# A change to a kernel

A Trainium2 kernel in raw Bass for eight cores. Each change is traced through the code before it is run; then its result is given, and at the end why.

## The kernel

This version passes the check below. Parts that the changes do not touch are left out, as marked.

~~~python
from contextlib import ExitStack
import concourse.bass as bass
from concourse import mybir
ALU = mybir.AluOpType
ACT = mybir.ActivationFunctionType
AX = mybir.AxisListType
F32 = mybir.dt.float32
F32R = mybir.dt.float32r
BF16 = mybir.dt.bfloat16
I32 = mybir.dt.int32
EPS = 1e-5
MASKED = -1e30
CORES = 8
P = 128
def decoder_layer(nc, x, mask, ctx_t, ctx_k, pq, pk, pv, po, wq, bq_t, wk_t, bk_t, wv_t, bv_t, wo, bo, gamma, beta,
                  w_gate_t, w_up_t, w_down_t, out):
    SQ, D = x.shape
    SK = ctx_t.shape[1]
    HV = pv.shape[1]
    DK = 64
    H = HV // DK
    NP = H // 2
    KT = -(-SK // P)
    KL = SK - (KT - 1) * P
    FT = KT - 1
    SKP = SK + SK % 2
    BANK = 512
    CUTS = (0, BANK, 2 * BANK, 2 * BANK + (SK - 2 * BANK) // 4 * 2, SK)
    CH = len(CUTS) - 1
    HID = w_gate_t.shape[1]
    HT = HID // P
    TEMP = 1.0 / float(DK) ** 0.5
    SHARP = float(DK) ** 0.5
    GROUPS = H // 4
    with ExitStack() as ctx:
        def sb(name, shape, dt=F32):
            return ctx.enter_context(nc.sbuf_tensor(name, shape, dt))
        def pb(name, shape):
            return ctx.enter_context(nc.psum_tensor(name, shape, F32))
        def sem(name):
            return ctx.enter_context(nc.semaphore(name))
        w_pq, w_pk, w_pv = sb("w_pq", [P, HV]), sb("w_pk", [P, HV]), sb("w_pv", [P, HV])
        w_po = sb("w_po", [P, NP, D])
        w_wq = sb("w_wq", [P, HV])
        w_wk = sb("w_wk", [P, NP, D])
        w_wv = sb("w_wv", [P, NP, D])
        w_wo = sb("w_wo", [P, NP, D])
        bq_c, bk_c, bv_c = sb("bq_c", [P, NP]), sb("bk_c", [P, NP]), sb("bv_c", [P, NP])
# ... lines 49 to 52 left out
        ctx_raw = sb("ctx_raw", [P, SKP])
        keys_raw = sb("keys_raw", [P, KT, D])
        ident = sb("ident", [P, P])
# ... lines 56 to 59 left out
        bk_heads, bq_heads = sb("bk_heads", [P, NP, 2]), sb("bq_heads", [P, 2])
# ... lines 61 to 63 left out
        w_vo = sb("w_vo", [P, H, D])
        gate_w, up_w = sb("gate_w", [P, HID]), sb("up_w", [P, HID])
        down_w = sb("down_w", [P, HT, D])
        ctx_hi, ctx_lo = sb("ctx_hi", [P, SKP], F32R), sb("ctx_lo", [P, SKP], F32R)
        keys_hi, keys_lo = sb("keys_hi", [P, KT, D], F32R), sb("keys_lo", [P, KT, D], F32R)
        x_in = sb("x_in", [P, 2, D])
# ... lines 70 to 80 left out
        head_ones = sb("head_ones", [P, 2])
        qs = sb("qs", [P, NP, P])
        q_c = sb("q_c", [P, NP, P])
        qf_hi, qf_lo = sb("qf_hi", [P, H, P], F32R), sb("qf_lo", [P, H, P], F32R)
        t_bk, t_bk8 = sb("t_bk", [P, H]), sb("t_bk8", [P, H])
        mx, mx3, nb, ebias = sb("mx", [P, H, CH]), sb("mx3", [P, H]), sb("nb", [P, H]), sb("ebias", [P, H])
        spare = sb("spare", [P, 1])
        sums, sum1, rsum = sb("sums", [P, H, CH]), sb("sum1", [P, H]), sb("rsum", [P, H])
# ... lines 89 to 95 stand in the diff
        o_self_t = probs[:, 1, 0:HV].rearrange("p (c n) -> p c n", c=NP)
        ps_s = pb("ps_s", [P, 4, 512])
        ps_t = [pb("ps_t0", [P, 512]), pb("ps_t1", [P, 512])]
        ps_zy = pb("ps_zy", [P, 2, 512])
        ps_z, ps_y = ps_zy[:, 0, :], ps_zy[:, 1, :]
        x_got, mask_got = sem("x_got"), sem("mask_got")
        pq_got, pk_got, pv_got, po_got = sem("pq_got"), sem("pk_got"), sem("pv_got"), sem("po_got")
        wq_got, wk_got, wv_got, wo_got = sem("wq_got"), sem("wk_got"), sem("wv_got"), sem("wo_got")
        ctx_got, keys_got = sem("ctx_got"), sem("keys_got")
        bias_got, rows_got, ffn_got = sem("bias_got"), sem("rows_got"), sem("ffn_got")
# ... lines 106 to 112 stand in the diff
        var_done, rstd_done = sem("var_done"), sem("rstd_done")
        xn0_done, xt0_mm, warm_done, xt0_dve = sem("xn0_done"), sem("xt0_mm"), sem("warm_done"), sem("xt0_dve")
        xn_done, xt_mm, xt_cp = sem("xn_done"), sem("xt_mm"), sem("xt_cp")
        qs_mm, ks_mm, qs_done, ks_done = sem("qs_mm"), sem("ks_mm"), sem("qs_done"), sem("ks_done")
# ... lines 117 to 124 stand in the diff
        g1_done = sem("g1_done")
        t_mm, t_done = sem("t_mm"), sem("t_done")
        qf_mm, qfhi_done, qflo_done = sem("qf_mm"), sem("qfhi_done"), sem("qflo_done")
        s_mm, ebias_done, exp_done = sem("s_mm"), sem("ebias_done"), sem("exp_done")
        pt_mm, pthi_done, ptlo_done = sem("pt_mm"), sem("pthi_done"), sem("ptlo_done")
        av_mm, z_cp, zlast_cp, y_mm, y_added = (sem(n) for n in ("av_mm", "z_cp", "zlast_cp", "y_mm", "y_added"))
# ... lines 131 to 136 stand in the diff
        QF_PARTS = [(0, 0, 1), (1, 0, 1), (0, 1, 3), (1, 1, 3), (0, 4, 4), (1, 4, 4)]
        def qf_bank(part):
            return ps_t[part][:, :] if part < 2 else ps_zy[:, part % 2, :]
        def qf_part(part):
            a, p0, n = QF_PARTS[part]
            src = qf_bank(part)[:, 0:n * P].rearrange("p (c n) -> p c n", n=P)
            heads = slice(2 * p0 + a, 2 * (p0 + n - 1) + a + 1, 2)
            return src, qf_hi[:, heads, :], qf_lo[:, heads, :]
        def qf_parts_for(h):
            return max(i + 1 for i, (a, p0, n) in enumerate(QF_PARTS) if a == h % 2 and p0 <= h // 2 < p0 + n)
        def logit_bank(g):
# ... lines 148 to 155 stand in the diff
        def vo_bank(n, a):
            return (ps_s[:, a, :], ps_zy[:, a, :])[n]
        def y_last(a):
# ... lines 159 to 168 stand in the diff
        def group_tiles(g):
            return range(4 * g, min(4 * g + 4, KT))
        def tile_keys(i):
            return P if i < FT else KL
        def turned_group(u, g):
            j, a, n = u // 2, u % 2, tile_keys(4 * g)
            tiles = slice(group_tiles(g).start, group_tiles(g).stop)
# ... lines 176 to 180 left out
        def _(sp):
            def load(s, dst, src):
                sp.dma_start(dst, src).then_inc(s, 16)
            load(x_got, x_in[:, :, :], x.rearrange("(t p) d -> p t d", p=P))
# ... lines 185 to 195 stand in the diff
            load(wo_got, w_wo[:, :, :], wo.rearrange("(c p) d -> p c d", p=P))
            load(wk_got, w_wk[:, :, :], wk_t)
            load(keys_got, keys_raw[:, 0:FT, :], ctx_k[0:FT * P].rearrange("(i p) d -> p i d", p=P))
            load(keys_got, keys_raw[0:KL, FT, :], ctx_k[FT * P:SK])
# ... lines 200 to 209 left out
        def _(pool):
            steps = [0]
            def then(ins):
                steps[0] += 1
                ins.then_inc(pool_step, 1)
                pool.wait_ge(pool_step, steps[0])
# ... lines 216 to 231 left out
            then(pool.memset(bq_heads[:, :], 0.0))
            pool.memset(ctx_raw[:, SK:SKP], 0.0).then_inc(pad_done, 1)
            pool.wait_ge(pad_done, 1)
            inverse_root(0, 2)
# ... lines 236 to 252 stand in the diff
                cols = slice(CUTS[k], CUTS[k + 1] if k < CH - 1 else SKP)
                pool.tensor_tensor(ctx_lo[:, cols], ctx_raw[:, cols], ctx_hi[:, cols].bitcast(F32),
                                   ALU.subtract).then_inc(ctx_split, 1)
                pool.wait_ge(ctx_split, k + 1)
            own_products(0)
            pool.wait_ge(ctxhi_done, 1)
            context_rest(0)
            context_rest(1)
# ... lines 261 to 266 stand in the diff
                pool.wait_ge(keyshi_done, k + 1)
                pool.tensor_tensor(keys_lo[0:rows, tiles, :], keys_raw[0:rows, tiles, :],
                                   keys_hi[0:rows, tiles, :].bitcast(F32), ALU.subtract).then_inc(keys_split, 1)
                pool.wait_ge(keys_split, k + 1)
            then(pool.memset(ones[:, :], 1.0))
            pool.wait_ge(wo_got, 16)
# ... lines 273 to 275 left out
            while half:
                ins = pool.tensor_tensor(bv_wo[:, 0:half, :], bv_wo[:, 0:half, :], bv_wo[:, half:2 * half, :], ALU.add)
# ... lines 278 to 281 left out
            pool.wait_ge(bv_done, 1)
            pool.wait_ge(ffn_got, 48)
            for k, (scaled, whole) in enumerate(((gate_w[:, :], gate_int[:, :]), (up_w[:, :], up_int[:, :]),
# ... lines 285 to 290 stand in the diff
        @block.tensor
        def _(pe):
            def fold_values(first, last):
                for p in range(first, last):
                    for a in range(2):
                        rows = slice(a * DK, (a + 1) * DK)
                        mm = pe.matmul(vo_bank(p // 4, a)[:, p % 4 * P:(p % 4 + 1) * P], w_wv[rows, p, :],
                                       w_wo[rows, p, :], start=True, stop=True)
                    mm.then_inc(fold_mm, 1)
# ... lines 300 to 306 left out
            def stay_warm(n, bank):
                for _k in range(n):
                    pe.matmul(bank[:, 0:P], warm[:, :], warm[:, :], start=True, stop=True)
# ... lines 310 to 319 left out
            def self_q(n):
                for p in range(4 * n, 4 * n + 4):
                    mm = pe.matmul(ps_t[n][:, (p % 4) * P:(p % 4 + 1) * P], w_pq[:, p * P:(p + 1) * P], xt0[:, 0:P],
                                   start=True, stop=True)
                mm.then_inc(qs_mm, 1)
            def self_k(n):
                for p in range(2 * n, 2 * n + 2):
                    dst, cols = ps_s[:, n, (p % 2) * SQ:(p % 2 + 1) * SQ], slice(p * P, (p + 1) * P)
                    mm = pe.matmul(dst, w_pk[:, cols], xt0[:, :], start=True, stop=True)
                mm.then_inc(ks_mm, 1)
            def logits(g):
                banks = logit_bank(g)
                for j in range(2):
                    p = 2 * g + j
                    for a in range(2):
                        rows = slice(a * DK, (a + 1) * DK)
                        mm = pe.matmul(banks[:, a, j, :], qs[rows, p, :], ks[rows, p, :], start=False, stop=(j == 1))
                        if j == 1:
                            mm.then_inc(logit_mm, 1)
            def masks(g):
                for a in range(2):
                    mask_logits(logit_bank(g)[:, a])
            def diagonal(k):
# ... lines 343 to 349 stand in the diff
                pe.wait_ge(qs_done, n + 1)
                pe.matmul(ps_t[n][:, :], xt0[:, 0:P], w_pv[:, n * BANK:(n + 1) * BANK], start=True,
                          stop=True).then_inc(vs_mm, 1)
# ... lines 353 to 413 stand in the diff
            pe.wait_ge(bk_done, 1)
            for a in range(2):
# ... lines 416 to 443 stand in the diff
                                   start=True, stop=True)
                mm.then_inc(t_mm, 1)
            def scores(u, c):
# ... lines 447 to 459 stand in the diff
                pe.wait_ge(exp_done, CH * u + chunks_for(g))
                if TG * u + g >= 2:
                    pe.wait_ge(ptlo_done, TG * u + g - 1)
                for i in group_tiles(g):
                    n = tile_keys(i)
                    mm = pe.transpose(ps_t[g % 2][0:n, (i % 4) * P:(i % 4 + 1) * P], probs[:, u % 2, i * P:i * P + n],
                                      ident[:, :])
                mm.then_inc(pt_mm, 1)
            def context_sum(j, s, z, first, last):
# ... lines 469 to 472 left out
                return pe.matmul(z, c[0:n, i, :], pt[0:n, j % 2, i, :, :].rearrange("p a n -> p (a n)"),
                                 start=first, stop=last)
            def weigh(j, first, last):
# ... lines 476 to 483 stand in the diff
                if first < last == AV_STEPS:
                    pe.wait_ge(ptlo_done, TG * (2 * j + 2))
                for s in range(first, last):
                    mm = context_sum(j, s, ps_z[:, 0:2 * P], s == 0, s == AV_STEPS - 1)
                    if s == AV_STEPS - 1:
                        mm.then_inc(av_mm, 1)
            def project(j):
# ... lines 491 to 493 left out
                for a in range(2):
                    mm = pe.matmul(ps_y[:, a * P:(a + 1) * P], z_sb[:, j % 2, a, :], w_vo[:, 2 * j + a, :],
                                   start=True, stop=True)
                mm.then_inc(y_mm, 1)
            AV_STEPS = 3 * KT
# ... lines 499 to 550 stand in the diff
                    some(2)
                    turn(u, 3)
                    some(3)
                else:
                    some(0)
                    turn(u, 0)
                    some(1)
# ... lines 558 to 560 left out
                    last = NP - 1
# ... lines 562 to 599 left out
        def _(act):
# ... lines 601 to 611 left out
            def exp_self(g, i):
                act.wait_ge(nmax_done, 2 * g + i // 2 + 1)
                logit = logit_bank(g)[:, i // 2, i % 2, :]
                act.activation(logit, logit, ACT.Exp, bias=nmx[:, 4 * g + i:4 * g + i + 1],
                               accum_out=sums_s[:, 4 * g + i:4 * g + i + 1]).then_inc(es_done, 1)
            def exp_diagonal(k):
                heads = slice(k * H // 2, (k + 1) * H // 2)
                act.wait_ge(gap_done, k + 1)
                act.activation(e_diag[:, heads], gap[:, heads], ACT.Exp).then_inc(ediag_done, 1)
            act.wait_ge(xt0_mm, 2)
# ... lines 622 to 642 stand in the diff
            def cross_bias(p, src):
                act.activation(q_c[:, p, :], src, ACT.Identity, bias=bq_c[:, p:p + 1]).then_inc(qc_act, 1)
            def round_queries(part):
                act.wait_ge(qf_mm, part + 1)
                src, hi, _lo = qf_part(part)
                if part < 2:
                    act.activation(hi, src, ACT.Identity, bias=kq_bias[:, part:part + 1]).then_inc(qfhi_done, 1)
                else:
                    act.activation(hi, src, ACT.Copy).then_inc(qfhi_done, 1)
            act.wait_ge(wqk_cp, 1)
            round_queries(0)
# ... lines 654 to 665 stand in the diff
                    if u >= 2:
                        act.wait_ge(pt_mm, TG * (u - 1))
                w = chunk_width(c)
# ... lines 669 to 671 left out
            def round_turned(u, g):
                j, a = u // 2, u % 2
                act.wait_ge(pt_mm, TG * u + g + 1)
                if g == 0 and a == 0 and j >= 2:
                    act.wait_ge(av_mm, j - 1)
                src, hi, _lo = turned_group(u, g)
                act.activation(hi, src, ACT.Copy).then_inc(pthi_done, 1)
            def copy_z(j):
                act.wait_ge(av_mm, j + 1)
                if j >= 2:
                    act.wait_ge(y_mm, j - 1)
# ... lines 683 to 706 stand in the diff
            act.activation(spare[:, :], spare[:, :], ACT.Silu).then_inc(spare_done, 1)
            act.wait_ge(xt2_mm, 1)
            act.activation(xt2[:, :], ps_t[0][:, 0:P], ACT.Copy).then_inc(xt2_cp, 1)
# ... lines 710 to 717 left out
        def _(dve):
            steps = [0]
            def mark(ins):
                steps[0] += 1
                ins.then_inc(dve_step, 1)
                return steps[0]
            def then(ins):
                dve.wait_ge(dve_step, mark(ins))
# ... lines 726 to 745 left out
            def keep_k(n):
                dve.wait_ge(ks_mm, n + 1)
                dve.tensor_copy(ks[:, 2 * n:2 * n + 2, :],
                                ps_s[:, n, :].rearrange("p (c n) -> p c n", n=SQ)).then_inc(ks_done, 1)
            def maxima_self(g, a):
                dve.wait_ge(logit_mm, 2 * g + a + 1)
                cols = slice(4 * g + 2 * a, 4 * g + 2 * a + 2)
                dve.tensor_reduce(nmx[:, cols], logit_bank(g)[:, a], AX.X, ALU.max, negate=True).then_inc(nmax_done, 1)
            def diagonal_gap(k):
                heads = slice(k * H // 2, (k + 1) * H // 2)
# ... lines 756 to 762 stand in the diff
                dve.wait_ge(es_done, heads.stop)
                inverted = mark(dve.reciprocal(rsum_s[:, heads], sums_s[:, heads]))
                dve.wait_ge(ediag_done, heads.start // 8 + 1)
                dve.wait_ge(dve_step, inverted)
                then(dve.tensor_tensor(w_diag[:, heads], e_diag[:, heads], rsum_s[:, heads], ALU.mult))
            def weigh_values(heads):
                n, first = heads.stop - heads.start, heads.start % 8 * DK
                dve.wait_ge(vs_mm, heads.start // 8 + 1)
                dve.tensor_tensor(o_self[:, heads.start * DK:heads.stop * DK].rearrange("p (h k) -> p h k", k=DK),
                                  ps_t[heads.start // 8][:, first:first + n * DK].rearrange("p (h k) -> p h k", k=DK),
                                  w_diag[:, heads].unsqueeze(2).broadcast_to([P, n, DK]), ALU.mult).then_inc(os_done, 1)
            def copy_turned(n, first, last):
                dve.wait_ge(ot_mm, n)
                dve.tensor_copy(o_self_t[:, first:last, :],
# ... lines 777 to 813 stand in the diff
            rest_summed = []
            def centre_rest():
                dve.wait_ge(dve_step, rest_summed[0])
# ... lines 817 to 839 left out
            def copy_share(k, first, last, bank):
                dve.wait_ge(t_mm, k + 1)
                heads = slice(2 * first, 2 * last)
                share = bank[:, 0:2 * (last - first)]
                dve.tensor_copy(t_bk[:, heads], share)
                dve.tensor_scalar(t_bk8[:, heads], share, TEMP, None, ALU.mult).then_inc(t_done, 1)
            def maximum(u, c):
                dve.wait_ge(s_mm, CH * u + (FIRST_ORDER.index(c) if u == 0 else c) + 1)
                return dve.tensor_reduce(mx[:, u, c:c + 1], ps_s[:, c, 0:chunk_width(c)], AX.X, ALU.max)
            def first_maxima(u):
                return dve.tensor_reduce(mx3[:, u:u + 1], mx[:, u, 0:CH - 1], AX.X, ALU.max)
            def exp_bias(u):
# ... lines 852 to 862 stand in the diff
                                       ALU.add))
                dve.tensor_scalar(ebias[:, u:u + 1], nb[:, u:u + 1], -TEMP, t_bk8[:, u:u + 1], ALU.mult,
                                  ALU.add).then_inc(ebias_done, 1)
            def rest_turned(u, g):
# ... lines 867 to 870 left out
                src, hi, lo = turned_group(u, g)
                dve.tensor_tensor(lo, src, hi.bitcast(F32), ALU.subtract).then_inc(ptlo_done, 1)
            def sum_weights(j):
                dve.wait_ge(exp_done, CH * (2 * j + 2))
                heads = slice(2 * j, 2 * j + 2)
                return dve.tensor_reduce(sum1[:, heads], sums[:, heads, :], AX.X, ALU.add)
            def inverse_weights(j):
                heads = slice(2 * j, 2 * j + 2)
                return dve.reciprocal(rsum[:, heads], sum1[:, heads])
            def add_head(j, a):
                dve.wait_ge(y_mm, j + 1 if j < NP - 1 else j + 1 + a)
                return dve.scalar_tensor_tensor(out=y[:, :],
                                                in0=ps_y[:, a * P:(a + 1) * P] if j < NP - 1 else y_last(a),
                                                scalar=rsum[:, 2 * j + a:2 * j + a + 1], in1=y[:, :],
                                                op0=ALU.mult, op1=ALU.add)
            query_rest(0)
# ... lines 887 to 906 stand in the diff
                    maximum(u + 1, 1)
                rest_turned(u, 0)
                if more:
# ... lines 910 to 921 stand in the diff
                    centre_rest()
                if j >= 0 and u % 2 == 0:
                    dve.wait_ge(dve_step, inverted)
                    added = mark(add_head(j, 0))
# ... lines 926 to 932 stand in the diff
            summed = [mark(sum_weights(j)) for j in (NP - 2, NP - 1)]
            dve.wait_ge(dve_step, summed[-1])
            inverted = [mark(inverse_weights(j)) for j in (NP - 2, NP - 1)]
            dve.wait_ge(dve_step, inverted[-1])
# ... lines 937 to 978 left out
    rows = x.shape[1] // 2
# ... lines 980 to 983 left out
    heads = a["L0_attn_P_q"].shape[0]
# ... lines 985 to 1006 left out
    for core in range(CORES):
# ... lines 1008 to 1028 left out
~~~

## The check

Each version is built for the chip and then run in the instruction-level simulator with its race detector on. The run must end, and the outputs must be finite and agree with the reference within bounds. A version can fail by a data race, a semaphore race, a deadlock, NaN or inf, wrong values, a read of memory that it has not written, or a refusal by the build. The simulator fills memory that was never written with NaN and refuses most reads of bytes that still belong to an earlier tile.

## Change 1, to the kernel above

~~~diff
--- before.py
+++ after.py
@@ -89,7 +89,9 @@
         probs = sb("probs", [P, 2, SK])
         pt_hi, pt_lo = sb("pt_hi", [P, 2, KT, 2, P], F32R), sb("pt_lo", [P, 2, KT, 2, P], F32R)
         z_sb = sb("z_sb", [P, 2, 2, P])
-        h_gate, h_act, h_t = sb("h_gate", [P, HT, P]), sb("h_act", [P, HT, P]), sb("h_t", [P, HT, P])
+        h_all = sb("h_all", [P, 3, HT, P])
+        h_gate, h_act, h_t = h_all[:, 0], h_all[:, 1], h_all[:, 2]
+        qf_raw = h_all[:, :, :, :].rearrange("p k c n -> p (k c) n")
         ks = w_vo[:, :, :].rearrange("p h d -> p (h d)").rearrange("p (c n) -> p c n", n=SQ)
         qk_prod = probs[:, 1, 0:HV].rearrange("p (c n) -> p c n", c=NP)
         o_self = probs[:, 0, 0:HV]
@@ -106,7 +108,7 @@
         ident_done, identb_done = sem("ident_done"), sem("identb_done")
         mask_done = sem("mask_done")
         ones_done, pad_done, bk_done, bv_done = sem("ones_done"), sem("pad_done"), sem("bk_done"), sem("bv_done")
-        ctxhi_done, ctx_split, keyshi_done, keys_split = (sem(n) for n in ("ctxhi_done", "ctx_split", "keyshi_done",
+        ks1_done, ctxhi_done, ctx_split, keyshi_done, keys_split = (sem(n) for n in ("ks1_done", "ctxhi_done", "ctx_split", "keyshi_done",
                                                                             "keys_split"))
         ffn_scaled, spare_done = sem("ffn_scaled"), sem("spare_done")
         dve_step, pool_step = sem("dve_step"), sem("pool_step")
@@ -117,8 +119,8 @@
         xt0_act, prod_done, diag_mm = sem("xt0_act"), sem("prod_done"), sem("diag_mm")
         gap_done, ediag_done = sem("gap_done"), sem("ediag_done")
         logit_mm, nmax_done, es_done = sem("logit_mm"), sem("nmax_done"), sem("es_done")
-        vs_mm, os_done, ot_mm, ot_cp, ys_mm, x1_done = (sem(n) for n in ("vs_mm", "os_done", "ot_mm", "ot_cp", "ys_mm",
-                                                                         "x1_done"))
+        vs_mm, os_done, ot_mm, ot_cp, ys_mm, x1_done = (sem(n) for n in ("vs_mm", "os_done", "ot_mm",
+                                                                                  "ot_cp", "ys_mm", "x1_done"))
         wqt_mm, wqt_cp, wqk_mm, wqk_cp = sem("wqt_mm"), sem("wqt_cp"), sem("wqk_mm"), sem("wqk_cp")
         fold_mm, vo_cp, bo_mm, bo_done = sem("fold_mm"), sem("vo_cp"), sem("bo_mm"), sem("bo_done")
         qc_mm, qc_act, qc_dve = sem("qc_mm"), sem("qc_act"), sem("qc_dve")
@@ -131,6 +133,7 @@
         gate_mm, up_mm, gate_done, hact_done, down_mm = (sem(n) for n in ("gate_mm", "up_mm", "gate_done", "hact_done",
                                                                            "down_mm"))
         fin_done, out_put = sem("fin_done"), sem("out_put")
+        qraw_done, qpool_done, qpool_hi = sem("qraw_done"), sem("qpool_done"), sem("qpool_hi")
         x2c_done, xt2_mm, xt2_cp, ht_mm, ht_cp = (sem(n) for n in ("x2c_done", "xt2_mm", "xt2_cp", "ht_mm", "ht_cp"))
         htlast_cp, var3_done, rstd3_done = sem("htlast_cp"), sem("var3_done"), sem("rstd3_done")
         block = ctx.enter_context(nc.Block())
@@ -148,8 +151,8 @@
             banks = (ps_zy[:, :, :], ps_s[:, 0:2, :], ps_s[:, 2:4, :], ps_zy[:, :, :])[g]
             return banks.rearrange("p a (j n) -> p a j n", j=2)
         def turned(first, n=1):
-            bank = (ps_s[:, 0, :], ps_s[:, 1, :], ps_s[:, 3, :], ps_t[first % 2][:, :])[first // 2]
-            col = first % 2 * P
+            bank, col = ((ps_s[:, 0, :], first * P) if first < 4 else (ps_s[:, 1, :], (first - 4) * P) if first < 6
+                         else (ps_s[:, 3, :], (first - 6) * P))
             return bank[:, col:col + n * P]
         def up_bank(c):
             return (ps_s[:, 3, :], ps_z, ps_y)[c]
@@ -159,10 +162,10 @@
             return (ps_z, ps_s[:, 2, :])[a][:, 0:P]
         def chunk_width(c):
             return CUTS[c + 1] - CUTS[c]
-        WARM, LEAD_WARM, VALUE_WARM, TURN_WARM = 32, 6, 10, 12
-        DIAG = ps_s[:, 0, 0:H], ps_s[:, 2, 2 * P:2 * P + H]
+        WARM, LEAD_WARM = 42, 4
+        DIAG = ps_t[1][:, 0:H]
         Y_SELF = ps_s[:, 2, 0:P]
-        WQ_TURN = ps_t[1][:, 0:P]
+        WQ_TURN = ps_s[:, 3, 3 * P:4 * P]
         FIRST_ORDER = (2, 0, 1, 3)
         TAIL_WARM = 13
         TG = -(-KT // 4)
@@ -185,11 +188,11 @@
             load(pq_got, w_pq[:, :], pq)
             load(pk_got, w_pk[:, :], pk)
             load(mask_got, mask_in[:, :], mask)
+            load(ctx_got, ctx_raw[:, 0:SK], ctx_t)
             load(pv_got, w_pv[:, :], pv)
             load(bias_got, bq_c[:, :], bq_t)
             load(bias_got, bk_c[:, :], bk_t)
             load(bias_got, bv_c[:, :], bv_t)
-            load(ctx_got, ctx_raw[:, 0:SK], ctx_t)
             load(wq_got, w_wq[:, :], wq)
             load(po_got, w_po[:, :, :], po.rearrange("(c p) d -> p c d", p=P))
             load(wv_got, w_wv[:, :, :], wv_t)
@@ -236,17 +239,11 @@
             pool.wait_ge(mask_got, 16)
             pool.tensor_copy(mask_b[:, :, :], mask_in[:, :].unsqueeze(1).broadcast_to([P, 2, SQ])).then_inc(mask_done, 1)
             pool.wait_ge(mask_done, 1)
-            pool.wait_ge(bias_got, 48)
-            for a in range(2):
-                rows = slice(a * DK, (a + 1) * DK)
-                then(pool.tensor_copy(bq_heads[rows, a:a + 1], bq_c[rows, 0:1]))
-            then(pool.tensor_copy(bk_heads[0:DK, :, 0], bk_c[0:DK, :]))
-            pool.tensor_copy(bk_heads[DK:P, :, 1], bk_c[DK:P, :]).then_inc(bk_done, 1)
-            pool.wait_ge(bk_done, 1)
             def own_products(k):
                 half = slice(k * NP // 2, (k + 1) * NP // 2)
                 pool.wait_ge(qs_done, k + 1)
-                pool.wait_ge(ks_done, 2 * k + 2)
+                pool.wait_ge(ks_done, 2 * k + 1 - k)
+                pool.wait_ge(ks1_done, 1)
                 pool.tensor_tensor(qk_prod[:, half, :], qs[:, half, :], ks[:, half, 0:P], ALU.mult).then_inc(prod_done, 1)
                 pool.wait_ge(prod_done, k + 1)
             def context_rest(k):
@@ -261,6 +258,13 @@
             own_products(1)
             context_rest(2)
             context_rest(3)
+            pool.wait_ge(bias_got, 48)
+            for a in range(2):
+                rows = slice(a * DK, (a + 1) * DK)
+                then(pool.tensor_copy(bq_heads[rows, a:a + 1], bq_c[rows, 0:1]))
+            then(pool.tensor_copy(bk_heads[0:DK, :, 0], bk_c[0:DK, :]))
+            pool.tensor_copy(bk_heads[DK:P, :, 1], bk_c[DK:P, :]).then_inc(bk_done, 1)
+            pool.wait_ge(bk_done, 1)
             inverse_root(1)
             pool.wait_ge(xn_done, 1)
             for k, (rows, tiles) in enumerate(((P, slice(0, FT)), (KL, slice(FT, KT)))):
@@ -285,6 +289,13 @@
                                                  (down_w[:, :, :], down_int[:, :, :]))):
                 pool.tensor_scalar(scaled, whole, 1.0 / 127.0, None, ALU.mult).then_inc(ffn_scaled, 1)
                 pool.wait_ge(ffn_scaled, k + 1)
+            for part in range(4, len(QF_PARTS)):
+                _src, hi, lo = qf_part(part)
+                raw = qf_raw[:, 4 * (part - 4):4 * (part - 3), :]
+                pool.wait_ge(qraw_done, part - 3)
+                pool.tensor_copy(hi, raw).then_inc(qpool_hi, 1)
+                pool.wait_ge(qpool_hi, part - 3)
+                pool.tensor_tensor(lo, raw, hi.bitcast(F32), ALU.subtract).then_inc(qpool_done, 1)
             inverse_root(2)
             pool.wait_ge(var3_done, 1)
             pool.tensor_tensor(rstd3[:, :], var3[:, :], nhalf[:, 0:1], ALU.pow).then_inc(rstd3_done, 1)
@@ -343,7 +354,7 @@
                 pe.wait_ge(ones_done, 1)
                 pe.wait_ge(prod_done, k + 1)
                 for p in range(k * NP // 2, (k + 1) * NP // 2):
-                    mm = pe.matmul(DIAG[k][:, 2 * p:2 * p + 2], qk_prod[:, p, :], head_ones[:, :], start=True, stop=True)
+                    mm = pe.matmul(DIAG[:, 2 * p:2 * p + 2], qk_prod[:, p, :], head_ones[:, :], start=True, stop=True)
                 mm.then_inc(diag_mm, 1)
             def values(n):
                 pe.wait_ge(pv_got, 16)
@@ -353,61 +364,65 @@
             pe.wait_ge(pq_got, 16)
             pe.wait_ge(xt0_dve, 1)
             self_q(0)
+            self_q(1)
             pe.wait_ge(pk_got, 16)
             pe.wait_ge(xt0_act, 1)
             self_k(0)
-            self_q(1)
+            self_k(1)
             pe.wait_ge(mask_done, 1)
             masks(0)
             pe.wait_ge(qs_done, 1)
             pe.wait_ge(ks_done, 1)
             logits(0)
-            self_k(1)
             self_k(2)
-            pe.wait_ge(ks_done, 2)
+            pe.wait_ge(ks1_done, 1)
             masks(1)
             logits(1)
             self_k(3)
+            diagonal(0)
             pe.wait_ge(qs_done, 2)
-            pe.wait_ge(ks_done, 4)
+            pe.wait_ge(ks_done, 3)
             masks(2)
             logits(2)
-            values(0)
             pe.wait_ge(es_done, 4)
             masks(3)
             logits(3)
-            pe.wait_ge(wq_got, 16)
-            pe.transpose(WQ_TURN, w_wq[:, 0:P], ident[:, :]).then_inc(wqt_mm, 1)
-            pe.wait_ge(es_done, 8)
-            diagonal(0)
-            pe.wait_ge(wqt_cp, 1)
-            values(1)
-            stay_warm(VALUE_WARM, ps_s[:, 1, :])
+            values(0)
+            pe.wait_ge(gap_done, 1)
+            diagonal(1)
             def turn_self(c):
                 return pe.transpose(turned(c), o_self[:, c * P:(c + 1) * P], ident[:, :])
             def project_self(c):
                 return pe.matmul(Y_SELF, o_self_t[:, c, :], w_po[:, c, :], start=False, stop=(c == NP - 1))
-            for g in range(2):
-                pe.wait_ge(os_done, g + 1)
-                turn_self(2 * g)
-                turn_self(2 * g + 1).then_inc(ot_mm, 1)
             pe.wait_ge(es_done, 12)
-            diagonal(1)
-            pe.wait_ge(wv_got, 16)
-            pe.wait_ge(wo_got, 16)
-            pe.wait_ge(ot_cp, 2)
-            fold_values(0, 4)
+            pe.wait_ge(wq_got, 16)
+            pe.transpose(WQ_TURN, w_wq[:, 0:P], ident[:, :]).then_inc(wqt_mm, 1)
+            pe.wait_ge(os_done, 1)
+            for c in range(4):
+                mm = turn_self(c)
+            mm.then_inc(ot_mm, 1)
+            pe.wait_ge(gap_done, 2)
+            values(1)
+            pe.matmul(Y_SELF, ident[:, :], x_in[:, 0, :], start=True, stop=False)
             pe.wait_ge(po_got, 16)
-            pe.wait_ge(gap_done, 2)
-            pe.matmul(Y_SELF, ident[:, :], x_in[:, 0, :], start=True, stop=False)
-            for c in range(4):
-                project_self(c)
-            pe.wait_ge(os_done, 3)
+            pe.wait_ge(ot_cp, 1)
+            project_self(0)
+            project_self(1)
+            pe.wait_ge(os_done, 2)
             turn_self(4)
             turn_self(5).then_inc(ot_mm, 1)
-            pe.wait_ge(ot_cp, 3)
+            project_self(2)
+            pe.wait_ge(wqt_cp, 1)
+            pe.wait_ge(os_done, 3)
+            turn_self(6)
+            turn_self(7).then_inc(ot_mm, 1)
+            project_self(3)
+            pe.wait_ge(ot_cp, 2)
             project_self(4)
             project_self(5)
+            pe.wait_ge(ot_cp, 3)
+            project_self(6)
+            project_self(7).then_inc(ys_mm, 1)
             pe.wait_ge(es_done, H)
             pe.wait_ge(wqt_cp, 1)
             pe.wait_ge(wk_got, 16)
@@ -416,28 +431,25 @@
                 rows = slice(a * DK, (a + 1) * DK)
                 pe.matmul(ps_zy[:, a, 0:P], wq_turned[rows, :], w_wk[rows, 0, :], start=True, stop=True)
             pe.matmul(ps_y[:, P:P + 2], w_wk[:, 0, :], bq_heads[:, :], start=True, stop=True).then_inc(wqk_mm, 1)
-            for c in range(NP - 2, NP):
-                pe.wait_ge(os_done, c - 2)
-                turn_self(c).then_inc(ot_mm, 1)
-            for c in range(NP - 2, NP):
-                pe.wait_ge(ot_cp, c - 2)
-                mm = project_self(c)
-            mm.then_inc(ys_mm, 1)
+            pe.wait_ge(wv_got, 16)
+            pe.wait_ge(wo_got, 16)
+            fold_values(0, 4)
             pe.wait_ge(wqk_cp, 1)
-            fold_values(4, NP)
-            stay_warm(TURN_WARM, ps_t[1])
+            fold_values(4, 6)
             def cross_q(first, last, bank):
                 for p in range(first, last):
                     mm = pe.matmul(bank[:, (p - first) * P:(p - first + 1) * P], w_wq[:, p * P:(p + 1) * P], xt1[:, :],
                                    start=True, stop=True)
                 mm.then_inc(qc_mm, 1)
             def fold_queries(part):
-                a, p0, n = QF_PARTS[part]
-                rows = slice(a * DK, (a + 1) * DK)
+                _a, p0, n = QF_PARTS[part]
                 for j in range(n):
-                    mm = pe.matmul(qf_bank(part)[:, j * P:(j + 1) * P], w_wk[rows, p0 + j, :], q_c[rows, p0 + j, :],
-                                   start=True, stop=True)
-                mm.then_inc(qf_mm, 1)
+                    for a in range(2):
+                        rows = slice(a * DK, (a + 1) * DK)
+                        mm = pe.matmul(qf_bank(part + a)[:, j * P:(j + 1) * P], w_wk[rows, p0 + j, :],
+                                       q_c[rows, p0 + j, :], start=True, stop=True)
+                        if j == n - 1:
+                            mm.then_inc(qf_mm, 1)
             def bk_share(first, last, bank):
                 for p in range(first, last):
                     mm = pe.matmul(bank[:, 2 * (p - first):2 * (p - first) + 2], q_c[:, p, :], bk_heads[:, p, :],
@@ -447,13 +459,15 @@
                 last = CUTS[c + 1] if c < CH - 1 else SKP
                 keys, dst = slice(CUTS[c], last), ps_s[:, c, 0:last - CUTS[c]]
                 first = c == (FIRST_ORDER[0] if u == 0 else 0)
-                if first:
+                if first and u < 8:
                     pe.wait_ge(qfhi_done, qf_parts_for(u))
+                elif first:
+                    pe.wait_ge(qpool_done, qf_parts_for(u) - 4)
                 if u > 0:
                     pe.wait_ge(exp_done, CH * (u - 1) + c + 1)
                 pe.matmul(dst, qf_hi[:, u, :], ctx_hi[:, keys], start=True, stop=False)
                 pe.matmul(dst, qf_hi[:, u, :], ctx_lo[:, keys], start=False, stop=False)
-                if first:
+                if first and u < 8:
                     pe.wait_ge(qflo_done, qf_parts_for(u))
                 pe.matmul(dst, qf_lo[:, u, :], ctx_hi[:, keys], start=False, stop=True).then_inc(s_mm, 1)
             def turn(u, g):
@@ -476,8 +490,7 @@
                 if first == 0 < last:
                     pe.wait_ge(ptlo_done, TG * (2 * j + 2) - 1)
                     if j == 0:
-                        pe.wait_ge(qflo_done, 5)
-                        pe.wait_ge(t_done, 2)
+                        pe.wait_ge(qraw_done, 2)
                         pe.wait_ge(keys_split, 2)
                     else:
                         pe.wait_ge(z_cp, j)
@@ -499,52 +512,57 @@
             AV_CUTS = (0, 3, 6, 18, 18, 21, 25, AV_STEPS, AV_STEPS)
             pe.wait_ge(xn_done, 1)
             pe.transpose(ps_t[0][:, 0:P], xn1[:, :], ident[:, :]).then_inc(xt_mm, 1)
+            fold_values(6, NP)
             pe.wait_ge(xt_cp, 1)
             for a in range(2):
                 pe.matmul(qf_bank(a)[:, 0:P], w_qk[:, a, :], xt1[:, :], start=True, stop=True).then_inc(qf_mm, 1)
-            cross_q(0, 4, ps_s[:, CH - 1, :])
-            pe.wait_ge(ctx_split, 2)
-            for c in FIRST_ORDER:
-                if c == CH - 1:
-                    pe.wait_ge(qc_act, 4)
-                scores(0, c)
-            pe.wait_ge(qflo_done, 1)
-            bk_share(0, 4, ps_t[0][:, :])
-            pe.wait_ge(vo_cp, 4)
-            fold_queries(2)
-            fold_queries(3)
+            cross_q(0, 1, ps_s[:, CH - 1, :])
+            pe.wait_ge(ctx_split, 4)
+            scores(0, FIRST_ORDER[0])
+            scores(0, FIRST_ORDER[1])
+            pe.wait_ge(qc_act, 1)
+            bk_share(0, 1, ps_t[0][:, :])
+            scores(0, FIRST_ORDER[2])
+            scores(0, FIRST_ORDER[3])
             pe.wait_ge(qflo_done, 2)
-            cross_q(4, NP, ps_t[1][:, :])
+            cross_q(1, 4, ps_t[1][:, :])
+            pe.wait_ge(t_done, 1)
+            cross_q(4, NP, ps_t[0][:, :])
             for u in range(H):
                 j = u // 2 - 1
                 def some(k):
                     if j >= 0:
                         weigh(j, AV_CUTS[4 * (u % 2) + k], AV_CUTS[4 * (u % 2) + k + 1])
-                if u + 1 < H:
+                if u == 1:
+                    for c in range(CH):
+                        scores(2, c)
+                    turn(1, 0)
+                    turn(1, 1)
+                    pe.wait_ge(t_done, 2)
+                    pe.wait_ge(qflo_done, 4)
+                    fold_queries(4)
+                    turn(1, 2)
+                    turn(1, 3)
+                    bk_share(2, NP, ps_t[1][:, 3 * P:])
+                elif u + 1 < H:
                     scores(u + 1, 0)
                     if u == 0:
-                        pe.wait_ge(t_done, 1)
+                        pe.wait_ge(qc_dve, 2)
                     turn(u, 0)
                     scores(u + 1, 1)
-                    if u == 0:
-                        pe.wait_ge(qc_dve, 1)
+                    if u == 2:
+                        pe.wait_ge(t_done, 3)
                     some(0)
                     turn(u, 1)
                     scores(u + 1, 2)
                     scores(u + 1, 3)
                     some(1)
                     if u == 0:
-                        pe.wait_ge(qflo_done, 4)
-                        fold_queries(4)
-                    if u == 1:
-                        pe.wait_ge(qflo_done, 5)
-                        bk_share(4, NP, ps_z)
+                        pe.wait_ge(vo_cp, 4)
+                        fold_queries(2)
+                        bk_share(1, 2, ps_z[:, 3 * P:])
                     turn(u, 2)
-                    if u == 1:
-                        pe.wait_ge(vo_cp, 4)
-                        fold_queries(5)
                     if u == 3:
-                        pe.wait_ge(qflo_done, len(QF_PARTS))
                         value_bias(ps_y[:, 0:P])
                     if u % 2 == 0 and u >= 4:
                         project(u // 2 - 2)
@@ -622,21 +640,23 @@
             act.activation(xt0[:, P:SQ], ps_s[:, 2, 0:P], ACT.Copy).then_inc(xt0_act, 1)
             keep_q(0)
             keep_q(1)
-            for g in range(GROUPS - 1):
+            act.wait_ge(ks_mm, 2)
+            act.activation(ks[:, 2:4, :], ps_s[:, 1, :].rearrange("p (c n) -> p c n", n=SQ), ACT.Copy).then_inc(ks1_done, 1)
+            act.wait_ge(ctx_got, 16)
+            act.wait_ge(pad_done, 1)
+            act.activation(ctx_hi[:, :], ctx_raw[:, :], ACT.Copy).then_inc(ctxhi_done, 1)
+            for g in range(GROUPS):
                 for i in range(4):
                     exp_self(g, i)
-            exp_diagonal(0)
-            for i in range(2):
-                exp_self(GROUPS - 1, i)
+                if g == 1:
+                    exp_diagonal(0)
             exp_diagonal(1)
-            for i in range(2, 4):
-                exp_self(GROUPS - 1, i)
+            act.wait_ge(keys_got, 32)
+            for rows, tiles in ((P, slice(0, FT)), (KL, slice(FT, KT))):
+                act.activation(keys_hi[0:rows, tiles, :], keys_raw[0:rows, tiles, :], ACT.Copy).then_inc(keyshi_done, 1)
             act.wait_ge(wqk_mm, 1)
             act.activation(w_qk[:, :, :], ps_zy[:, :, 0:P], ACT.Copy)
             act.activation(kq_bias[:, :], ps_y[:, P:P + 2], ACT.Copy).then_inc(wqk_cp, 1)
-            act.wait_ge(keys_got, 32)
-            for rows, tiles in ((P, slice(0, FT)), (KL, slice(FT, KT))):
-                act.activation(keys_hi[0:rows, tiles, :], keys_raw[0:rows, tiles, :], ACT.Copy).then_inc(keyshi_done, 1)
             act.wait_ge(fold_mm, 4)
             copy_vo(0, 4, 0)
             copy_vo(0, 4, 1)
@@ -654,12 +674,13 @@
             round_queries(1)
             act.wait_ge(qc_mm, 1)
             act.wait_ge(bias_got, 48)
-            for p in range(4):
-                cross_bias(p, ps_s[:, CH - 1, p * P:(p + 1) * P])
+            cross_bias(0, ps_s[:, CH - 1, 0:P])
             act.wait_ge(fold_mm, NP)
             copy_vo(4, NP, 0)
             copy_vo(4, NP, 1)
-            round_queries(2)
+            def keep_raw(part):
+                act.wait_ge(qf_mm, part + 1)
+                act.activation(qf_raw[:, 4 * (part - 4):4 * (part - 3), :], qf_part(part)[0], ACT.Copy).then_inc(qraw_done, 1)
             def exps(u, c):
                 if c == 0:
                     act.wait_ge(ebias_done, u + 1)
@@ -683,24 +704,37 @@
                 act.activation(z_sb[:, j % 2, :, :], ps_z[:, 0:2 * P].rearrange("p (a n) -> p a n", a=2),
                                ACT.Copy).then_inc(z_cp, 1)
             exps(0, 0)
-            round_queries(3)
-            for u in range(H):
+            for u in range(2):
                 exps(u, 1)
-                if u > 0:
-                    round_turned(u - 1, 3)
+                exps(u, 2)
+                exps(u, 3)
+                if u == 1:
+                    round_turned(0, 3)
+                round_turned(u, 0)
+                round_turned(u, 1)
+                if u == 0:
+                    act.wait_ge(t_mm, 2)
+                    round_queries(2)
+                    exps(1, 0)
+                    round_queries(3)
+                    round_turned(0, 2)
+                else:
+                    exps(2, 0)
+                    keep_raw(4)
+                    keep_raw(5)
+                    round_turned(1, 2)
+            for u in range(2, H):
+                exps(u, 1)
+                round_turned(u - 1, 3)
                 if u % 2 == 0 and u >= 4:
                     copy_z(u // 2 - 2)
                 exps(u, 2)
                 round_turned(u, 0)
                 exps(u, 3)
                 round_turned(u, 1)
-                if u == 0:
-                    round_queries(4)
                 round_turned(u, 2)
                 if u + 1 < H:
                     exps(u + 1, 0)
-                if u == 1:
-                    round_queries(5)
             round_turned(H - 1, 3)
             copy_z(NP - 2)
             act.wait_ge(spare_done, 2)
@@ -756,7 +790,7 @@
                 dve.wait_ge(diag_mm, k + 1)
                 dve.wait_ge(nmax_done, GROUPS * (k + 1))
                 dve.tensor_tensor(gap[:, heads].rearrange("p (g a j) -> p g a j", a=2, j=2),
-                                  DIAG[k][:, heads].rearrange("p (g j a) -> p g a j", a=2, j=2),
+                                  DIAG[:, heads].rearrange("p (g j a) -> p g a j", a=2, j=2),
                                   nmx[:, heads].rearrange("p (g a j) -> p g a j", a=2, j=2),
                                   ALU.add).then_inc(gap_done, 1)
             def weights(heads):
@@ -777,37 +811,27 @@
                                 turned(first, last - first).rearrange("p (c n) -> p c n", n=P)).then_inc(ot_cp, 1)
             keep_k(0)
             maxima_self(0, 0)
-            keep_k(1)
             maxima_self(0, 1)
             keep_k(2)
             maxima_self(1, 0)
             maxima_self(1, 1)
             keep_k(3)
+            diagonal_gap(0)
             maxima_self(2, 0)
             maxima_self(2, 1)
-            dve.wait_ge(ctx_got, 16)
-            dve.wait_ge(pad_done, 1)
-            dve.tensor_copy(ctx_hi[:, :], ctx_raw[:, :]).then_inc(ctxhi_done, 1)
-            maxima_self(GROUPS - 1, 0)
-            maxima_self(GROUPS - 1, 1)
+            weights(slice(0, 8))
+            maxima_self(3, 0)
+            maxima_self(3, 1)
+            weigh_values(slice(0, 8))
+            diagonal_gap(1)
             dve.wait_ge(wqt_mm, 1)
             dve.tensor_copy(wq_turned[:, :], WQ_TURN).then_inc(wqt_cp, 1)
-            diagonal_gap(0)
-            weights(slice(0, 8))
-            weigh_values(slice(0, 4))
-            weigh_values(slice(4, 8))
-            copy_turned(1, 0, 2)
-            copy_turned(2, 2, 4)
-            diagonal_gap(1)
-            weights(slice(8, 12))
+            copy_turned(1, 0, 4)
+            weights(slice(8, H))
             weigh_values(slice(8, 12))
-            copy_turned(3, 4, 6)
-            weights(slice(12, 14))
-            weigh_values(slice(12, 14))
-            weights(slice(14, H))
-            weigh_values(slice(14, H))
-            copy_turned(4, NP - 2, NP - 1)
-            copy_turned(5, NP - 1, NP)
+            weigh_values(slice(12, H))
+            copy_turned(2, 4, 6)
+            copy_turned(3, 6, NP)
             dve.wait_ge(ys_mm, 1)
             normalise(1, [Y_SELF], [xn1[:, :]], xn_done)
             dve.tensor_copy(x1[:, :], Y_SELF).then_inc(x1_done, 1)
@@ -852,11 +876,12 @@
                 third = mark(maximum(u, CH - 2 if u > 0 else FIRST_ORDER[CH - 2]))
                 maximum(u, CH - 1)
                 dve.wait_ge(dve_step, third)
-                if u == 8:
+                if u == 2:
                     dve.wait_ge(t_done, 2)
+                if u == 4:
+                    dve.wait_ge(t_done, 3)
                 three = mark(first_maxima(u))
                 if u == 0:
-                    copy_share(0, 0, 4, ps_t[0][:, :])
                     dve.wait_ge(t_done, 1)
                 dve.wait_ge(dve_step, three)
                 then(dve.tensor_scalar(nb[:, u:u + 1], mx[:, u, CH - 1:CH], mx3[:, u:u + 1], t_bk[:, u:u + 1], ALU.max,
@@ -887,20 +912,43 @@
             query_rest(1)
             for c in FIRST_ORDER[:CH - 2]:
                 maximum(0, c)
+            copy_share(0, 0, 1, ps_t[0][:, :])
             exp_bias(0)
+            def keep_queries(k, first, last, bank):
+                dve.wait_ge(qc_mm, k)
+                dve.wait_ge(bias_got, 48)
+                dve.tensor_tensor(q_c[:, first:last, :],
+                                  bank[:, 0:(last - first) * P].rearrange("p (c n) -> p c n", n=P),
+                                  bq_c[:, first:last].unsqueeze(2).broadcast_to([P, last - first, P]),
+                                  ALU.add).then_inc(qc_dve, 1)
+            keep_queries(2, 1, 4, ps_t[1])
+            keep_queries(3, 4, NP, ps_t[0])
+            maximum(1, 0)
+            maximum(1, 1)
+            exp_bias(1)
+            rest_turned(0, 0)
+            rest_turned(0, 1)
             query_rest(2)
-            dve.wait_ge(qc_mm, 2)
-            dve.wait_ge(bias_got, 48)
-            dve.tensor_tensor(q_c[:, 4:NP, :], ps_t[1][:, 0:(NP - 4) * P].rearrange("p (c n) -> p c n", n=P),
-                              bq_c[:, 4:NP].unsqueeze(2).broadcast_to([P, NP - 4, P]), ALU.add).then_inc(qc_dve, 1)
+            copy_share(1, 1, 2, ps_z[:, 3 * P:])
+            rest_turned(0, 2)
+            maximum(2, 0)
+            maximum(2, 1)
+            rest_turned(0, 3)
+            exp_bias(2)
             query_rest(3)
-            for u in range(H):
+            rest_turned(1, 0)
+            rest_turned(1, 1)
+            rest_turned(1, 2)
+            summed = mark(sum_weights(0))
+            dve.wait_ge(dve_step, summed)
+            for u in range(2, H):
                 more = u + 1 < H
                 j = u // 2 - 2
                 if more:
                     maximum(u + 1, 0)
-                if u > 0:
-                    rest_turned(u - 1, 3)
+                rest_turned(u - 1, 3)
+                if u == 2:
+                    copy_share(2, 2, NP, ps_t[1][:, 3 * P:])
                 if j >= 0 and u % 2 == 0:
                     inverted = mark(inverse_weights(j))
                 if more:
@@ -910,12 +958,6 @@
                     exp_bias(u + 1)
                 rest_turned(u, 1)
                 rest_turned(u, 2)
-                if u == 0:
-                    query_rest(4)
-                if u == 1:
-                    copy_share(1, 4, NP, ps_z)
-                if u == 2:
-                    query_rest(5)
                 if u == 3:
                     start_sums()
                 if u == 5:
@@ -926,7 +968,7 @@
                 if j >= 0 and u % 2 == 1:
                     dve.wait_ge(dve_step, added)
                     add_head(j, 1).then_inc(y_added, 1)
-                if j >= -1 and u % 2 == 1 and j + 1 < NP - 2:
+                if u % 2 == 1 and j + 1 < NP - 2:
                     summed = mark(sum_weights(j + 1))
                     dve.wait_ge(dve_step, summed)
             rest_turned(H - 1, 3)
~~~

### Trace

**1. The diff, in order.**
- `h_gate/h_act/h_t` become views of `h_all`; `qf_raw` is a view of the same bytes.
- New semaphores: `ks1_done`, `qraw_done`, `qpool_done`, `qpool_hi`.
- `turned`: chunks 0-3 in `ps_s` bank 0, 4-5 in bank 1, 6-7 in bank 3. `DIAG` moves to `ps_t[1]`, `WQ_TURN` to `ps_s` bank 3 columns 384-511.
- SP: `ctx_got` load earlier. Pool: bias heads later, changed `own_products` waits, query parts 4 and 5 split there.
- PE: self attention reordered; `fold_queries` does two parts; `bk_share` in three calls, into `ps_t[0]`, `ps_z[384:]`, `ps_t[1][384:]`.
- ACT: takes key block 1, `ctx_hi`, `keep_raw`; the first two heads are written out.
- DVE: new order, `keep_queries`, three `copy_share` calls.

**2. Sizes.** Four groups, `H // 4`, and the two 512-column `ps_t` banks in `values` fit H = 16, NP = 8, SQ = 256. The calls `turn(u, 3)` fit TG = 4. The exact SK is not printed.

**3. Self keys.** DVE runs `keep_k(0)`, `(2)`, `(3)`: `ks_done` reaches 3. ACT copies `ks[:, 2:4]` after `ks_mm` 2 and gives `ks1_done` 1. The wait `2 * k + 1 - k` is 1 for k=0 and 2+1-1 = 2 for k=1. Pairs 4-7 need key blocks 2 and 3, which are `ks_done` 2 and 3. Is k=1 short by one? It waits for `ks_done` 2, so block 3 (pairs 6, 7), written by `keep_k(3)`, is not covered by that wait.

**4. Another path for block 3?** Before `own_products(1)`, Pool waits `qs_done` 2, `ctxhi_done` 1, and the `ctx_split` values from its own work. `ctxhi_done` comes from ACT after `ks_mm` 2, `ctx_got` and `pad_done`; ACT has not waited on anything after `self_k(3)` by then. So `pool.tensor_tensor(qk_prod[:, half, :], qs..., ks[:, half, 0:P]` for pairs 4-7 may read `ks[:, 6:8]` while `keep_k(3)` writes it. `keep_k(3)` waits `ks_mm` 4, and on DVE follows `maxima_self(1, 1)`. Nothing in the printed code holds Pool for it: `ks1_done` 1 concerns block 1 only. This is an unordered read and write of SBUF.

**5. How likely is stale data in time?** Pool first does `context_rest(0)` and `(1)`, 512 columns each at GPSIMD pace, after ACT's whole `ctx_hi` copy, so block 3 has probably landed. The missing edge remains for a detector that follows order. On a chip a stale read could give NaN or wrong diagonal logits.

**6. Self logits.** `masks(1)` writes `ps_s` banks 0-1 after `ks_done` 1 and `ks1_done`. `masks(2)` writes banks 2-3 after `ks_done` 3. `masks(3)` reuses `ps_zy` after `es_done` 4. `diagonal(0)` overwrites `ps_t[1]`, still input of `keep_q(1)`; `prod_done` 1 needs `ks1_done`, and that ACT copy is behind `keep_q(1)` in a strict FIFO, so the bank is free. `diagonal(1)` waits `gap_done` 1 and `values(1)` waits `gap_done` 2.

**7. Turned outputs.** `WQ_TURN` follows `es_done` 12, when group 2 has left bank 3. `turn_self(6)` waits `wqt_cp`. `copy_turned(1,0,4)`, `(2,4,6)`, `(3,6,NP)` match `ot_mm` 1, 2, 3. `Y_SELF` has bank 2 to itself, so no other start flag clears its bits mid-sum. `o_self_t` shares bytes with `qk_prod`, whose last reader `diagonal(1)` precedes `ot_mm` on PE.

**8. Folds and first queries.** `fold_values(0, 4)` enters banks 0-1 after `ot_cp` 3. `fold_values(4, 6)` enters `ps_zy` after `wqk_cp`. `bk_share(0, 1, ps_t[0])` lost its explicit `qflo_done` 1 wait, but `scores(0, 2)` performs it. `cross_q(1, 4)` waits `qflo_done` 2; `cross_q(4, NP)` waits `t_done` 1. `turn(0, 0)` waits `qc_dve` 2.

**9. Query parts 2 and 3.** `fold_queries(2)` enters `ps_zy` after `vo_cp` 4 and raises `qf_mm` to 3 and 4, the two row tiles in different banks. `bk_share(1, 2, ps_z[:, 3 * P:])` then writes `ps_z` again; ACT has `act.wait_ge(t_mm, 2)` before reading it, and DVE's `query_rest(2)` follows ACT (its wait is in lines left out).

**10. Third share.** PE at u=1: `turn(1, 3)` writes `ps_t[1]` and gives `pt_mm` 8; then `bk_share(2, NP, ps_t[1][:, 3 * P:])` writes the same bank, giving `t_mm` 3. `round_turned(1, 3)` on ACT waits `pt_mm` 8 only. Preceding ACT waits are `ebias_done` 3, `qf_mm` 6, `pt_mm` 7; none reaches `t_mm` 3. So six matmuls of PE may write a bank that ACT reads, in the same quadrants. The Trainium skill's page on PSUM says two engines on one bank and quadrant collide even at different columns. The guard used in step 9 has no counterpart here. Were there 16 key tiles, the columns would overlap as well.

**11. Deadlock.** PE u=1: `scores(2, c)` needs `exp_done` 5-8, `qfhi_done` 3, `qflo_done` 3. ACT's `exps(1, *)` need `ebias_done` 2, given before DVE waits for `s_mm` 9. `fold_queries(4)` needs `qflo_done` 4; DVE's `query_rest(3)` follows `exp_bias(2)`, fed by those scores. `t_done` 3 follows `rest_turned(1, 3)`, which needs no later PE work. No cycle appears.

**12. Pool query parts.** `qf_raw` slots 0-7 are written by `keep_raw(4)` and `(5)` under `qf_mm` 5 and 6. Pool reads SBUF only. `scores(8)` waits `qpool_done` 1, `scores(9)` waits 2. `weigh` waits `qraw_done` 2 before `ps_z`. Heads 0-1, 2-3, 4-15 of `t_bk` are covered by `t_done` 1, 2, 3.

**13. Weighing.** Two missing edges stand: `own_products(1)` against `keep_k(3)` on the same SBUF bytes (step 4), met first, and the `ps_t[1]` bank between `bk_share` and `round_turned(1, 3)` (step 10). Timing probably hides both in values, but no semaphore orders either. The forecast is a data race.

Verdict before the run: it fails with a data race (chance of passing: 12 in 100).

### Result

The version failed with a data race.

~~~text
RaceCondition: Single-core race (core 0)
READ(w_vo) without proper synchronization with prior op WRITE(w_vo) which is DVE instruction #17, but this READ is only synchronized with DVE instructions through #14.
Prior Instruction I-1790 : DVE TensorCopy out=[dt.float32@w_vo_set+1536:[[2048, 128], [1, 512]]] in=[dt.float32@ps_s_set+1536:[[2048, 128], [1, 512]]]  update:S[ks_done]++1
Current Instruction I-114 :  PL TensorTensor out=[dt.float32@probs_set+2113:[[3202, 128], [1, 512]]] in=[dt.float32@qs_set+512:[[1024, 128], [1, 512]], dt.float32@w_vo_set+1024:[[2048, 128], [256, 4], [1, 128]]] op=AluOpType.mult  update:S[prod_done]++1
~~~

## Trying a fix

Steps 3 and 4 found this. The Pool read at w_vo_set+1024 is `own_products(1)`; DVE #17, writing w_vo_set+1536, is `keep_k(3)`. `ks_done` 2 reaches only #14; count 3 is needed. Step 10's `ps_t[1]` slip is mended with `t_mm` 3.

~~~diff
--- before.py
+++ after.py
@@ -243,5 +243,5 @@
                 half = slice(k * NP // 2, (k + 1) * NP // 2)
                 pool.wait_ge(qs_done, k + 1)
-                pool.wait_ge(ks_done, 2 * k + 1 - k)
+                pool.wait_ge(ks_done, 2 * k + 1)
                 pool.wait_ge(ks1_done, 1)
                 pool.tensor_tensor(qk_prod[:, half, :], qs[:, half, :], ks[:, half, 0:P], ALU.mult).then_inc(prod_done, 1)
@@ -726,4 +726,6 @@
             for u in range(2, H):
                 exps(u, 1)
+                if u == 2:
+                    act.wait_ge(t_mm, 3)
                 round_turned(u - 1, 3)
                 if u % 2 == 0 and u >= 4:
~~~

The new count is 1 for k=0 and 3 for k=1, exactly what DVE gives before each half is read. `keep_k(3)` needs no result of `own_products(1)`, so no cycle follows. The `t_mm` 3 wait is met by `bk_share(2, NP, ...)`, which PE issues straight after `turn(1, 3)`. The remaining risk is a later fault in the reordered score and query parts, partly in left-out lines, that the first race hid. Chance of passing: 81 in 100.

The patched version passed the check.

The run confirms that both waits can be met and that no reported race remains; the patched version was not run on a chip. The count 3 cures the reported fault. The `t_mm` 3 wait orders the `ps_t[1]` accesses of step 10, but no run tested it alone.

## Why change 1 failed

The rule comes from the code and the message: a counted wait covers only the increments up to its number. Before the change DVE made all four key copies, and Pool's `2 * k + 2` gave 4 at k=1, so every block was covered.

A chip has the same missing order, because engines synchronise only through semaphores; whether timing hides it was not run.

The trace in hindsight. The forecast of a data race was right; steps 3 and 4 decide it and hold. Step 5's view that the block has probably landed is a timing guess, not run. Step 9 leaned on a left-out wait in `query_rest`. The message also settles SK: `probs` has 3202 elements per partition, so 1601 keys and 13 tiles, and step 10's columns do not overlap.

Its bank conflict between `bk_share(2, NP, ps_t[1][:, 3 * P:])` and `round_turned(1, 3)` was not reported: the run stopped at the earlier race, and whether the detector reports accesses to different columns of one bank is not shown. In the failing version no printed semaphore orders the two, so it is a hazard on a chip. The patched version orders them, but its pass does not show that the check asked for it.

To carry over. When increments counted by a semaphore are removed, added, reordered or moved to another semaphore, list the remaining increments in order and recompute each wait for every loop index: it must reach the latest increment that stands for a block it reads, and a block counted elsewhere needs its own wait or another ordering.
